# A change to a kernel

A Trainium2 kernel in raw Bass. Each change is traced through the code before it is run; then its result is given, and at the end why.

## The inputs

From the reference program:

~~~python
kernel_name = 'mk_early_fusion_d1_tok_img768_r4_b605f3'
~~~

The reference program's inputs, by name, type and shape:

~~~text
x: float32 [32, 3, 96, 96]
txt: float32 [32, 128, 192]
L0_tok_ln_gamma: float32 [3840]
L0_tok_ln_beta: float32 [3840]
L0_tok_W: float32 [192, 3840]
L0_tok_b: float32 [192]
L0_attn_w_key: float32 [512, 192]
L0_attn_w_value: float32 [512, 192]
L0_attn_w_query: float32 [512, 192]
L0_attn_w_gate: float32 [8, 192]
L0_attn_w_out: float32 [192, 512]
L0_ffn_norm_w: float32 [192]
L0_ffn_router_w: float32 [8, 192]
L0_ffn_gate_w: float32 [8, 384, 192]
L0_ffn_up_w: float32 [8, 384, 192]
L0_ffn_down_w: float32 [8, 192, 384]
~~~

## The kernel

This version passes the check below. Parts that the changes do not touch are left out, as marked.

~~~python
import itertools
from contextlib import ExitStack
import concourse.bass as bass
from concourse import mybir
ALU = mybir.AluOpType
ACT = mybir.ActivationFunctionType
AX = mybir.AxisListType
F32 = mybir.dt.float32
F32R = mybir.dt.float32r
BF16 = mybir.dt.bfloat16
I32 = mybir.dt.int32
U32 = mybir.dt.uint32
P = 128
B = 32
D = 192
DH = 96
GRID = 6
NPATCH = GRID * GRID
CH = 3
PARTS = 5
PFEAT = 16 * 16 * PARTS * CH
SEQ = 164
TQ = 4
TILES = SEQ // TQ
PTILES = NPATCH // TQ
CHUNK = 16
TEXT0 = 2 * CHUNK
HEAD_S = 3 * CHUNK
CT_TILES = CHUNK // TQ
CHUNKS = -(-SEQ // CHUNK)
NH = 8
DK = 64
SPAD = CHUNKS * CHUNK
NE = 8
DE = 384
FC = DE // P
# ... lines 37 to 44 left out
WRITE = 0.1
C_KEY, C_TOK = 0, CHUNKS
C_MASK = C_TOK + TILES
C_STAT = C_MASK + CHUNK
# ... lines 49 to 51 left out
C_PAD = C_DEST + TILES
# ... lines 53 to 55 left out
C_ONE = C_PICK + CHUNK
C_ALL = C_ONE + 2
WCOLS = 30
# ... lines 59 to 72 stand in the diff
class Steps:
    def __init__(self, eng, sem):
        self.eng, self.sem, self.base, self.n = eng, sem, 0, 0
# ... lines 76 to 83 left out
    def link(self, ins):
        self.mark(ins)
        self.wait()
def build(nc, pixels, bands, text, W, bias, attn_w, par, norm_w, router_w, gu_w, down_w, consts, out):
    with ExitStack() as ctx:
        ctx.enter_context(nc.allow_non_contiguous_dma("small transposed parameters"))
        base0 = nc.sbuf_base + (-nc.sbuf_base) % 64
        top = [base0]
        def at(name, shape, dt, offset):
            return nc.alloc_sbuf_tensor_at(name, shape, dt, offset=offset)
# ... lines 94 to 103 left out
        def sem(name):
            return ctx.enter_context(nc.semaphore(name))
# ... lines 106 to 108 left out
        r_gh = room(2 * 2 * NH * D * 4)
        imgT = at("imgT", [P, 8, 4, CH, P], F32, r_w)
        band = [at(f"band{i}", [P, CH, 16, 64], F32, r_w + 49152 + 12288 * i) for i in range(2)]
        wraw = at("wraw", [P, WCOLS, D], F32, r_gh)
        aw = at("aw", [P, 3584], F32, r_gh)
        wkT = aw[0:DH, 0:1024].rearrange("p (m f) -> p m f", m=2)
        wvT = aw[0:DH, 1024:2048].rearrange("p (m f) -> p m f", m=2)
        wq = aw[:, 2048:2816].rearrange("p (c d) -> p c d", d=D)
        woT = aw[:, 2816:3584].rearrange("p (c d) -> p c d", d=D)
        x0 = at("x0", [P, D], F32, r_gh + 14336)
        x0n = at("x0n", [P, D], F32, r_gh + 15104)
        x0T = at("x0T", [DH, 2, SPAD], F32, r_gh + 15872)
        sqjunk = at("sqjunk", [P, CH, 16, 32], BF16, r_gh + 17280 + 1536)
        k0T, v0T = (at(n, [P, 4, SPAD], F32, r_gh + 17280 + 2816 * i) for i, n in enumerate(("k0T", "v0T")))
        r_wd = r_w + NE * 3 * 2 * DE * 4
        wa = at("wa", [P, NE * 3 * 2 * DE], F32R, r_w)
# ... lines 125 to 131 stand in the diff
        biasr = at("biasr", [1, D], F32, r_kv + 20096)
        rowsb = at("rowsb", [2, 2, D], F32, r_kv + 20864)
        keysT = at("keysT", [DH, 2, CHUNKS, P], F32, r_kv)
        valsT = at("valsT", [DH, 2, CHUNKS, P], F32, r_kv + 2 * CHUNKS * P * 4)
        hres = at("hres", [P, TILES * D], F32, r_hres)
        sm = at("sm", [P, 512], F32, r_gh + 4096)
        arow = [at(f"arow{i}", [P, D], F32, r_gh + 6144 + 768 * i) for i in range(2)]
        crow = [at(f"crow{i}", [P, XC], F32, r_gh + 7680 + 800 * i) for i in range(2)]
        xfd = [at(f"xf{p}", [P, CT_TILES, DROW], F32, r_gh + 9280 + 3136 * p) for p in range(XBUF)]
        r_ffn = r_kv
        xh = [at(f"xh{i}", [P, 2 * P], F32R, r_ffn + 1024 * i) for i in range(2)]
        xl = [at(f"xl{i}", [P, 2 * P], F32R, r_ffn + 2048 + 1024 * i) for i in range(2)]
# ... lines 144 to 151 left out
        top[0] = r_gh
# ... lines 153 to 161 left out
        top[0] = r_fix
        cst = sb("cst", [P, C_ALL])
        ident = sb("ident", [P, P])
        ltri = sb("ltri", [P, P], BF16)
        onesb = sb("onesb", [P, P], BF16)
        scb = sb("scb", [P, 2, D])
        sumwb, constb = scb[:, 0, :], scb[:, 1, :]
        onesf = sb("onesf", [P, P])
        qpar = sb("qpar", [P, Q_ALL])
        wgR = qpar[0:DH, Q_GATE:Q_NORM].rearrange("p (m f) -> p m f", m=2)
        nwab = qpar[:, Q_NORM:Q_GB]
# ... lines 173 to 181 left out
        sd2 = sb("sd2", [P, 48])
# ... lines 183 to 191 left out
        rs = sb("rs", [P, CHUNKS, 2, 4])
# ... lines 193 to 202 left out
        tmp = [at(f"tmp{i}", [P, D], F32, r_xT0 + 2048 + 768 * i) for i in range(2)]
# ... lines 204 to 214 left out
        bank = [ctx.enter_context(nc.psum_tensor(f"bank{i}", [P, 512], F32)) for i in range(5)]
# ... lines 216 to 220 left out
        s_attw, s_cst, s_par, s_bias, s_txt, s_x0 = (sem(n) for n in (
            "attn_weights_in", "consts_in", "params_in", "bias_in", "text_in", "batch0_in"))
# ... lines 223 to 230 stand in the diff
        s_wprep, s_row, s_rowm, s_spread, s_rowout = (sem(n) for n in (
            "patch_weights_ready", "row_mm", "rows_masked", "row_spread", "row_out"))
        s_router = sem("router_centred")
        s_sq = sem("squares")
        s_pat, s_patout, s_pv, s_psd = sem("patch_mm"), sem("patch_read"), sem("patch_var"), sem("patch_std")
        s_ptok = sem("patch_tokens")
        s_v0, s_sd0, s_x0n, s_x0t, s_x0T = (sem(n) for n in ("var0", "std0", "x0_norm", "x0T_mm", "x0T_out"))
# ... lines 238 to 245 stand in the diff
        s_rt, s_rows = sem("rows_mm"), sem("rows_out")
        s_o, s_h2, s_z, s_nu, s_ns, s_st0 = (sem(n) for n in (
# ... lines 248 to 250 left out
        s_scat = [[sem(f"scattered{p}_{j}") for j in range(4)] for p in range(XBUF)]
        s_hi, s_lo, s_cnt = sem("expert_high"), sem("expert_low"), sem("counts_ready")
# ... lines 253 to 262 left out
        s_yg = [sem(f"results_in{i}") for i in range(-(-TILES // GROUP))]
        s_fin, s_out = sem("final_ready"), [sem("out_stored_sp"), sem("out_stored_act")]
        out_q = out.rearrange("b (n q) d -> q b n d", q=TQ)
        hres3 = hres.rearrange("p (n d) -> p n d", d=D)
        block = ctx.enter_context(nc.Block())
        def seat(h):
            return NH // 2 * (h % 2) + h // 2
# ... lines 270 to 284 left out
        def nt(c):
            return min(CT_TILES, TILES - CT_TILES * c)
        def scattered(c):
# ... lines 288 to 296 stand in the diff
                          ydram[2 * P * t:2 * P * (t + n), :].rearrange("(n p k) d -> p n (k d)", p=P, k=2)
                          ).then_inc(s_yg[t // GROUP], 16)
        def store_results(eng, side):
            for t in range(0, TILES, GROUP):
                n = min(GROUP, TILES - t)
                eng.wait_ge(s_fin, t + n)
                for q in (2 * side, 2 * side + 1):
                    eng.dma_start(out_q[q][:, t:t + n, :], hres3[32 * q:32 * q + 32, t:t + n, :]).then_inc(s_out[side], 16)
        @block.sync
        def _(sp):
            for i in range(2):
                sp.dma_start(wraw[:, 15 * i:15 * i + 15, :], W[:, 15 * i:15 * i + 15, :]).then_inc(s_wraw[i], 16)
            for i in range(2):
# ... lines 310 to 337 stand in the diff
                n = sp.value_load(cti[0:1, 1, e:e + 1], min_val=0, max_val=TILES * P)
                sp.dma_start(disp[bass.ds(n + e * REGION, P), :], zrow[:]).then_inc(s_zf, 16)
            sp.wait_ge(s_zf, 16 * (NE + 1))
            sp.wait_ge(s_tab, 1)
            for p in range(XBUF):
                for j in range(4):
                    n = len([c for c in range(p, CHUNKS, XBUF) if 4 * c + j < TILES])
                    sp.wait_ge(s_scat[p][j], 32 * n)
            def load_slot(s, b, first=False):
                if not first:
                    sp.wait_ge(s_xst, s - 1)
                    sp.wait_ge(s_dest, s - 1)
                row = sp.value_load(tab[0:1, 0, bass.ds(s, 1)], min_val=0, max_val=NE * REGION)
                sp.dma_start(xs[b][:, 0:D], disp[bass.ds(row, P), 0:D]).then_inc(s_xs[b], 16)
                sp.dma_start(xs[b][:, D:2 * P + 3], disp[bass.ds(row, P), D1:DROW]).then_inc(s_xs[b], 16)
# ... lines 353 to 359 left out
            for b in range(2):
                sp.wait_ge(s_ys[b], 16 * ((SLOTS + 1 - b) // 2))
# ... lines 362 to 364 left out
            for side in range(2):
                sp.wait_ge(s_out[side], 16 * 2 * -(-TILES // GROUP))
        @block.scalar
        def _(act):
# ... lines 369 to 375 left out
            def square(out, src, k):
                nc.scalar.activation(out, src, ACT.Square, accum_out=sc[:, k // 12, k % 12:k % 12 + 1]).then_inc(s_sq, 1)
                act.wait_ge(s_sq, next(square_n))
            def squares(p):
                i, j = p // 3, p % 3
                lines = (0, 1) if i == 0 else (i + 1,)
                if j == 0:
                    for b in lines:
                        act.wait_ge(s_band[b], 16)
                for b in lines:
# ... lines 386 to 391 stand in the diff
            def std_text(g):
                a, b = LN_GROUPS[g]
                act.wait_ge(s_v1, g + 1)
                nc.scalar.activation(std1[:, a:b], mvt[:, a:b, 1], ACT.Sqrt, bias=cst[:, C_EPS:C_EPS + 1]).then_inc(s_sd1, 1)
            def add_norm(g):
                act.wait_ge(s_r1, g + 1)
                for t in range(*LN_GROUPS[g]):
# ... lines 399 to 434 stand in the diff
                act.wait_ge(s_t, 2 * c + half + 1)
                if c >= 2:
                    act.wait_ge(s_nu, c - 1)
                w = P * min(2, nt(c) - 2 * half)
                nc.scalar.copy(xT[c % 2][:, :, 256 * half:256 * half + w],
                               bank[1][0:DH, :].rearrange("p (m s) -> p m s", m=2)[:, :, 0:w]).then_inc(s_xT, 1)
            for g in range(2):
                act.wait_ge(s_kv, 2 * NH + NH + g - 1)
                nc.scalar.copy(keysT[:, :, 0:3, 64 * g:64 * g + 64],
                               bank[4 + g][0:DH, 0:384].rearrange("p (m c s) -> p m c s", m=2, c=3)).then_inc(s_kvout, 1)
            xT_out(0, 0)
            xT_out(0, 1)
            def rows(c):
# ... lines 448 to 450 left out
                nc.scalar.activation(crow[c % 2][:], bank[7][:, D:D + XC], ACT.Copy,
                                     scale=kgate[:, c:c + 1]).then_inc(s_rows, 1)
                nc.scalar.copy(arow[c % 2][:], bank[7][:, 0:D]).then_inc(s_rows, 1)
# ... lines 454 to 463 left out
            def norm2(c):
                act.wait_ge(s_s2, c + 1)
                n, x = nt(c), c % XBUF
                if c >= XBUF:
                    for j in range(n):
                        act.wait_ge(s_scat[x][j], scattered(c))
                nc.scalar.copy(xfd[x][:, 0:n, D + 1:DROW],
                               cst[:, C_DEST + 4 * c:C_DEST + 4 * c + n].unsqueeze(2).to_broadcast([P, n, 2]))
                nc.scalar.copy(xfd[x][:, 0:n, D], idxf[:, 8 * c:8 * c + 2 * n].rearrange("p (j k) -> p j k", k=2)[:, :, 0])
                for j in range(n):
                    nc.scalar.activation(xfd[c % XBUF][:, j, 0:D], hres3[:, 4 * c + j, :], ACT.Identity,
                                         scale=rs[:, c, 1, j:j + 1], bias=bb[:, c, 1, j:j + 1]).then_inc(s_xf, 1)
            def add_norm2(c):
                for j in range(nt(c)):
# ... lines 478 to 499 stand in the diff
            for c in range(CHUNKS):
                if c + 1 < CHUNKS:
                    xT_out(c + 1, 0)
                for n in turn_units(2 * c):
# ... lines 504 to 510 stand in the diff
                for n in turn_units(2 * c + 1):
                    high(n)
                if c + 2 < CHUNKS:
                    rows(c + 2)
# ... lines 515 to 520 stand in the diff
                if "x" in parts:
                    act.wait_ge(s_xst, k + 3)
                    nc.scalar.copy(xh[b][:], bank[5][:, 0:2 * P]).then_inc(s_xh, 1)
                if "s" in parts:
                    act.wait_ge(s_gu, k + 2)
                    nc.scalar.activation(sg[1 - b][:], bank[2 * (1 - b)][:, 0:DE], ACT.Silu).then_inc(s_sg, 1)
                if "h" in parts:
                    act.wait_ge(s_ht, k + 1)
                    nc.scalar.copy(hth[b][:], bank[4][:, 0:DE]).then_inc(s_hth, 1)
                if "t" in parts:
# ... lines 531 to 534 left out
                    nc.scalar.copy(ylo[o][:], bank[6 + o][:, D:2 * D]).then_inc(s_ylo, 1)
# ... lines 536 to 541 left out
            nc.scalar.activation(top8[:, 0:8 * TILES], top8[:, 0:8 * TILES], ACT.Exp).then_inc(s_exp, 1)
            store_results(act, 1)
        @block.gpsimd
        def _(pool):
            pool.memset(onesf[:], 1.0).then_inc(s_pool, 1)
            pool.memset(ident[:], 0.0).then_inc(s_pool, 1)
            pool.memset(onesb[:], 1.0).then_inc(s_pool, 1)
# ... lines 549 to 578 left out
        def _(pe):
# ... lines 580 to 582 left out
                    pe.wait_ge(s_wraw[k // 15], 16)
                pe.matmul(bank[4][0:2, 0:D], gb[:, k, :], wraw[:, k, :], start=(k == 0), stop=False)
# ... lines 585 to 590 stand in the diff
                    pe.wait_ge(s_wprep, 1)
# ... lines 592 to 602 stand in the diff
            pe.wait_ge(s_rowm, 1)
            pe.matmul(bank[4][:, 0:2 * D], onesf[0:2, :], rowsb[:].rearrange("p k d -> p (k d)"), start=True, stop=True
                      ).then_inc(s_spread, 1)
            pe.wait_ge(s_cons, 1)
            pe.wait_ge(s_router, 1)
# ... lines 608 to 620 stand in the diff
                return ins
            def values_of(h, m, which):
                o = 64 * (h % 2)
                return ((wq, k0T), (woT, v0T))[which][0][o:o + 64, h // 2, DH * m:DH * m + DH]
# ... lines 625 to 631 stand in the diff
                    for o in range(2):
                        ins = pe.matmul(bank[4 + 2 * (hp % 2) + o][0:DH, w * m:w * m + w], values_of(2 * hp + o, m, which),
                                        (k0T, v0T)[which][64 * o:64 * o + 64, hp, TEXT0:SPAD], start=True, stop=True)
                        if m:
                            ins.then_inc(s_kv, 1)
            def head_kv(which, hp):
                for m in range(2):
                    for o in range(2):
                        ins = pe.matmul(bank[4 + 2 * which + o][0:DH, 192 * m:192 * m + 192].rearrange(
                                            "p (c f) -> p c f", c=3)[:, :, CHUNK * hp:CHUNK * hp + CHUNK],
                                        values_of(2 * hp + o, m, which), (k0T, v0T)[which][64 * o:64 * o + 64, hp, 0:HEAD_S],
# ... lines 643 to 660 stand in the diff
                pe.matmul(bank[2][0:DH, o[0]:o[1]], onesf[:, 0:DH], selr[:, 1].rearrange("p n q -> p (n q)"),
                          start=True, stop=False)
# ... lines 663 to 685 stand in the diff
                if c or half:
                    pe.wait_ge(s_xT, 2 * c + half)
                for jj, t in enumerate(tiles):
                    for m in range(2):
                        ins = pe.transpose(bank[1][0:DH, 256 * m + P * jj:256 * m + P * jj + P],
                                           hres3[:, t, DH * m:DH * m + DH], ident[:])
                ins.then_inc(s_t, 1)
            def rows(c):
                if c:
                    pe.wait_ge(s_rows, 2 * c)
                for k in range(4):
                    pe.transpose(bank[7][:, DH * k:DH * k + DH], (keysT, valsT)[k // 2][:, k % 2, c, :], ident[0:DH, 0:DH])
# ... lines 698 to 716 left out
            def ranks(c):
# ... lines 718 to 720 left out
                pe.matmul(o, onesb[:], ecs[:, :, 0:nt(c)], start=False, stop=True).then_inc(s_pf, 1)
            def state(c):
                pe.wait_ge(s_ns, c + 1)
                for m in range(2):
                    ins = pe.matmul(bank[4][0:DH, XC * m:XC * m + XC], arow[c % 2][:, DH * m:DH * m + DH], crow[c % 2][:],
                                    start=False, stop=True, skip_group_check=True)
                ins.then_inc(s_nu, 1)
# ... lines 728 to 734 stand in the diff
            pe.wait_ge(s_st0, 1)
# ... lines 736 to 741 stand in the diff
                    pe.wait_ge(s_z, c)
                if c >= 2:
                    pe.wait_ge(s_pos, c - 1)
# ... lines 745 to 750 stand in the diff
                    past(c, 1)
                    last = present(c, 1)
                last.then_inc(s_o, 1)
# ... lines 754 to 759 stand in the diff
                    present(c, 2)
# ... lines 761 to 763 left out
                    state(c)
# ... lines 765 to 770 stand in the diff
            pe.wait_ge(s_pos, CHUNKS)
            pe.matmul(bank[6][:, RK + 64:RK + 64 + NE], onesb[:], ecs[:, :, nt(CHUNKS - 1)], start=True, stop=True
# ... lines 773 to 778 stand in the diff
                pe.reg_load(gate_reg[b], tab[0:1, 1, b:b + 1])
                pe.reg_load(down_reg[b], tab[0:1, 1, b:b + 1])
            def step(k, b, parts="xght"):
                if "x" in parts:
# ... lines 783 to 785 left out
                    for m in range(2):
                        ins = pe.transpose(bank[5][:, P * m:P * m + P], xs[b][:, P * m:P * m + P], ident[:])
                    ins.then_inc(s_xst, 1)
                if "g" in parts:
# ... lines 790 to 792 left out
                    for which in range(2):
                        high, low, rest = (wa[:, bass.ds(e * (6 * DE) + 2 * DE * r + DE * which, DE)] for r in range(3))
                        acc = bank[2 * o + which][:, 0:DE]
# ... lines 796 to 808 left out
                if "t" in parts:
# ... lines 810 to 812 left out
                    for c in range(FC):
                        both = bass.ds(e * (FC * 2 * D) + c * 2 * D, 2 * D)
                        high = bass.ds(e * (FC * 2 * D) + c * 2 * D, D)
# ... lines 816 to 826 left out
        def _(v):
# ... lines 828 to 831 left out
            for dr in range(-1, 3):
                if dr in (-1, 1):
                    v.wait_ge(s_wraw[(dr + 1) // 2], 16)
# ... lines 835 to 851 left out
            v.tensor_tensor(rowsb[:], bank[4][0:2, 0:D].unsqueeze(1).to_broadcast([2, 2, D]),
                            ident[0:2, 0:2].unsqueeze(2).to_broadcast([2, 2, D]), ALU.mult).then_inc(s_rowm, 1)
# ... lines 854 to 857 left out
            v.tensor_scalar(rw8[:], rw8[:], rwm[:], None, ALU.subtract).then_inc(s_router, 1)
# ... lines 859 to 862 left out
            st.mark(v.memset(rs[:], 1.0))
# ... lines 864 to 867 left out
            v.memset(x0T[:], 0.0).then_inc(s_zpad, 1)
# ... lines 869 to 871 left out
            router = bank[7][0:DH, 0:2 * NE].rearrange("p (m e) -> p m e", m=2)
            for i in range(2):
# ... lines 874 to 883 stand in the diff
                st.link(v.tensor_reduce(var, sc[:, j, 3 * i + 1:3 * i + 5], AX.X, ALU.add))
                st.link(v.tensor_tensor(q, mean, mean, ALU.mult))
                st.link(v.tensor_scalar(var, var, 1.0 / PFEAT, LN_EPS, ALU.mult, ALU.add))
                v.tensor_tensor(sd2[:, 16 + p:17 + p], var, q, ALU.subtract).then_inc(s_pv, 1)
# ... lines 888 to 901 stand in the diff
                for t in tiles:
                    st.mark(v.bn_stats(stats[:, t - at, :], hres3[:, t, :]))
                st.wait_apart()
                for t in tiles:
                    ins = v.bn_aggr(mvt[:, t, :], stats[:, t - at, :])
                return ins
            def stats1(g):
                a, b = LN_GROUPS[g]
                if g == 0:
                    v.wait_ge(s_txt, 16)
                bn1(range(a, b), a).then_inc(s_v1, 1)
            def scale1(g):
# ... lines 914 to 916 left out
                st.mark(v.reciprocal(rstd1[:, a:b], std1[:, a:b]))
                st.link(v.tensor_scalar(den1[:, a:b], std1[:, a:b], 1.0, None, ALU.add))
                st.mark(v.tensor_scalar(a1[:, a:b], rstd1[:, a:b], 1.0, None, ALU.add))
                v.scalar_tensor_tensor(out=b1[:, a:b], in0=mvt[:, a:b, 0], scalar=-1.0, in1=rstd1[:, a:b],
# ... lines 921 to 928 stand in the diff
                    scale1(p - 1)
                if p == 4:
# ... lines 931 to 934 left out
                    v.wait_ge(s_attw, 16)
                    st.link(v.tensor_reduce(wqm[:], wq, AX.X, ALU.add))
                    st.link(v.tensor_scalar(wqm[:], wqm[:], 1.0 / D, None, ALU.mult))
                    v.tensor_tensor(wq, wq, wqm[:].unsqueeze(2).to_broadcast([P, 4, D]), ALU.subtract).then_inc(s_wqc, 1)
                if p == 5:
                    v.wait_ge(s_sd0, 1)
# ... lines 941 to 976 stand in the diff
            v.tensor_tensor(kgate[:], kgate[:], cst[:, C_KEY:C_KEY + CHUNKS], ALU.mult).then_inc(s_kgr, 1)
            for g in range(2):
                v.wait_ge(s_kv, 3 * NH + NH + g - 1)
                v.tensor_copy(valsT[:, :, 0:3, 64 * g:64 * g + 64],
                              bank[6 + g][0:DH, 0:384].rearrange("p (m c s) -> p m c s", m=2, c=3)).then_inc(s_vvout, 1)
            v.wait_ge(s_kvout, NH + 2)
            v.memset(bank[4][0:DH, 0:2 * XC], 0.0).then_inc(s_st0, 1)
            st.wait()
            def mask(c):
                w = P * nt(c)
                v.wait_ge(s_sc, c + 1)
                v.tensor_tensor(sm[:, 0:w].rearrange("p (t b) -> p t b", b=B),
                                bank[0][:, 0:w].rearrange("p (t b) -> p t b", b=B),
                                cst[:, C_MASK:C_MASK + TQ * nt(c)].unsqueeze(2).to_broadcast([P, TQ * nt(c), B]),
                                ALU.mult).then_inc(s_sm, 1)
            def residual(c):
                for j in range(nt(c)):
# ... lines 994 to 996 left out
                    v.scalar_tensor_tensor(out=hres3[:, n, :], in0=pair4[:, j // 2, j % 2, 0:D], scalar=aD[:, n:n + 1],
                                           in1=hres3[:, n, :], op0=ALU.mult, op1=ALU.add).then_inc(s_h2, 1)
# ... lines 999 to 1013 left out
            def picks(c):
# ... lines 1015 to 1034 left out
                v.tensor_tensor_scan(ecs[:].rearrange("p e j -> p (e j)"), smask[:].rearrange("p e j -> p (e j)"),
                                     eb[:].rearrange("p e j -> p (e j)"), 0.0, ALU.mult, ALU.add).then_inc(s_e, 1)
                v.wait_ge(s_e, c + 1)
            def places(c):
# ... lines 1039 to 1042 left out
                st.link(v.tensor_tensor(ohm[:, 0:16 * n].rearrange("p (j k e) -> p j k e", k=2, e=NE),
                                        oh[:, 0:16 * n].rearrange("p (j k e) -> p j k e", k=2, e=NE),
                                        bank[6][:, RK:RK + NE * n].rearrange("p (e j) -> p j e", e=NE).unsqueeze(2)
                                        .to_broadcast([P, n, 2, NE]), ALU.mult))
# ... lines 1047 to 1050 left out
                v.scalar_tensor_tensor(out=posu[x][:, 0:2 * n], in0=fi, scalar=float(REGION), in1=rk,
                                       op0=ALU.mult, op1=ALU.add).then_inc(s_pos, 1)
            def scale2(c):
                n = nt(c)
                v.wait_ge(s_sd2, c + 1)
                st.link(v.reciprocal(rs[:, c, :, 0:n], sq[:, :, 0:n]))
                st.mark(v.tensor_scalar(a2[:, c, 0:n], rs[:, c, 0, 0:n], 1.0, None, ALU.add))
# ... lines 1058 to 1079 stand in the diff
                    low(n)
                residual(c)
# ... lines 1082 to 1087 left out
                for n in turn_units(2 * c + 1):
                    low(n)
# ... lines 1090 to 1116 left out
            def step(k, b, parts="xght"):
                if "x" in parts:
# ... lines 1119 to 1124 left out
                    v.tensor_tensor(xl[b][:], bank[5][:, 0:2 * P], xh[b][:].bitcast(F32), ALU.subtract).then_inc(s_xlo, 1)
                if "g" in parts:
                    o = 1 - b
                    v.wait_ge(s_sg, k + 2)
                    v.tensor_tensor(hh[o][:], sg[o][:], bank[2 * o + 1][:, 0:DE], ALU.mult).then_inc(s_hh, 1)
                if "h" in parts:
                    v.wait_ge(s_hth, k + 1)
                    v.tensor_tensor(htl[b][:], bank[4][:, 0:DE], hth[b][:].bitcast(F32), ALU.subtract).then_inc(s_htl, 1)
# ... lines 1133 to 1143 left out
            v.tensor_tensor(t3, t3, esum[:].unsqueeze(2).to_broadcast([P, TILES, 8]), ALU.subtract).then_inc(s_w, 1)
# ... lines 1145 to 1149 left out
            v.wait_ge(s_upd, TILES)
# ... lines 1151 to 1168 left out
def shape_constants():
# ... lines 1170 to 1179 left out
    for k in range(24):
        dr, s = k // 6 - 1, k // 3 % 2
# ... lines 1182 to 1206 left out
        for dr in range(-1, 3):
# ... lines 1208 to 1257 left out
~~~

## The check

Each version is built for the chip and then run in the instruction-level simulator with its race detector on. The run must end, and the outputs must be finite and agree with the reference within bounds. A version can fail by a data race, a semaphore race, a deadlock, NaN or inf, wrong values, a read of memory that it has not written, or a refusal by the build. The simulator fills memory that was never written with NaN and refuses most reads of bytes that still belong to an earlier tile.

## Change 1, to the kernel above

~~~diff
--- before.py
+++ after.py
@@ -59,14 +59,16 @@
 Q_GATE, Q_NORM, Q_GB = 0, 2 * P, 2 * P + 2
 Q_ALL = Q_GB + 2 * WCOLS
 EARLY = (0, 1, 2, 5, 6)
+LATE = (3, 4, 7, 8)
 DROW = D + 3
 TOKENS = B * SEQ
 GROUP = 4
 XC = D + NE
 AC = XC + NE
 DOWN_UNITS = 4
-UNITS = DOWN_UNITS + 3 * NE
-RING = 3
+UNITS = DOWN_UNITS + 2 * NE
+PATCH_BANK = (0, 1, 5, 6)
+PROJ_BANK = (4, 7, 2, 3)
 LN_GROUPS = ((9, 17), (17, 25), (25, 33), (33, 41), (0, 9))
 XBUF = 3
 TURNS = 2 * CHUNKS
@@ -125,7 +127,7 @@
         wa5 = wa[:].rearrange("p (e r w f) -> p e r w f", e=NE, r=3, w=2)
         wd = at("wd", [P, NE * FC * 2 * D], F32R, r_wd)
         wd4 = wd[:].rearrange("p (g h d) -> p g h d", h=2, d=D)
-        ring = [at(f"ring{i}", [P, DE], F32, r_gh + 18688 + 1536 * i) for i in range(RING)]
+        rest = at("rest", [P, 2, DE], F32R, r_gh + 18688)
         wcT = at("wcT", [P, 24, 193], F32, r_kv)
         rw8 = at("rw8", [NE, D], F32, r_kv + 18560)
         nw8 = at("nw8", [NE, D], F32, r_kv + 19328)
@@ -223,8 +225,7 @@
         s_wraw = [sem(f"patch_weights_in{i}") for i in range(2)]
         s_img = [sem(f"pixels_in{i}") for i in range(4)]
         s_band = [sem(f"band_in{i}") for i in range(4)]
-        s_rawd, s_rawm = sem("raw_down_in"), [sem(f"raw_main_in{e}") for e in range(NE)]
-        s_rawr = [sem(f"raw_rest_in{i}") for i in range(RING)]
+        s_rawd, s_rawe = sem("raw_down_in"), [sem(f"raw_expert_in{e}") for e in range(NE)]
         s_pool = sem("pool_steps")
         s_dve, s_act = sem("dve_steps"), sem("act_steps")
         s_cons = sem("pool_constants")
@@ -238,8 +239,8 @@
         s_wqc, s_rw8, s_h1, s_zpad = sem("queries_centred"), sem("router_in"), sem("text_normed"), sem("pads_zeroed")
         s_rsel, s_pick, s_head = sem("selection_ready"), sem("selection_mm"), sem("selection_out")
         s_k0, s_k0out, s_k0head, s_v0head = (sem(n) for n in ("projection_mm", "projection_out", "key_head_out", "value_head_out"))
-        s_kv, s_kvout, s_vvout, s_g8, s_g8out, s_gs, s_kgr = (sem(n) for n in (
-            "kv_mm", "keys_out", "vals_out", "gate_mm", "gate_out", "gate_picked", "gate_ready"))
+        s_kv, s_kvout, s_vtout, s_vvout, s_g8, s_g8out, s_gs, s_kgr = (sem(n) for n in (
+            "kv_mm", "keys_out", "vals_text_out", "vals_out", "gate_mm", "gate_out", "gate_picked", "gate_ready"))
         s_v1, s_sd1, s_r1 = sem("var1"), sem("std1"), sem("rstd1")
         s_t, s_xT = sem("xT_mm"), sem("xT_out")
         s_sc, s_sm = sem("scores_mm"), sem("scores_masked")
@@ -288,9 +289,10 @@
             return 32 * (c // XBUF)
         def unit(n):
             k = n - DOWN_UNITS
-            return None if k < 0 else (k // 3, k % 3)
+            return None if k < 0 else (k // 2, k % 2)
         def turn_units(t):
-            return range(t * UNITS // TURNS, (t + 1) * UNITS // TURNS)
+            n = UNITS - DOWN_UNITS
+            return range(DOWN_UNITS + t * n // TURNS, DOWN_UNITS + (t + 1) * n // TURNS)
         def load_results(eng, t):
             n = min(GROUP, TILES - t)
             eng.dma_start(yall[:, 2 * D * t:2 * D * (t + n)].rearrange("p (n w) -> p n w", n=n),
@@ -310,28 +312,30 @@
                 sp.dma_start(imgT[:, 2 * i:2 * i + 2], pixels[:, 2 * i:2 * i + 2]).then_inc(s_img[i], 16)
             for i in range(2):
                 sp.dma_start(band[i][:], bands[:, i]).then_inc(s_band[i], 16)
+            sp.dma_start(hres3[:, PTILES:TILES, :], text).then_inc(s_txt, 16)
             sp.dma_start(imgT[:, 4:6], pixels[:, 4:6]).then_inc(s_img[2], 16)
-            sp.dma_start(hres3[:, PTILES:TILES, :], text).then_inc(s_txt, 16)
             sp.wait_ge(s_wprep, 1)
             sp.wait_ge(s_row, 1)
             for q in range(TQ):
                 sp.dma_start(x0[32 * q:32 * q + 32, :], text[32 * q]).then_inc(s_x0, 16)
+            sp.dma_start(aw[:], attn_w).then_inc(s_attw, 16)
+            sp.wait_ge(s_sq, 12)
+            sp.dma_start(band[0][:], bands[:, 2]).then_inc(s_band[2], 16)
             sp.dma_start(imgT[:, 6:8], pixels[:, 6:8]).then_inc(s_img[3], 16)
-            sp.dma_start(aw[:], attn_w).then_inc(s_attw, 16)
-            for i in range(2):
-                sp.wait_ge(s_sq, 12 + 9 * i)
-                sp.dma_start(band[i][:], bands[:, 2 + i]).then_inc(s_band[2 + i], 16)
+            sp.dma_start(wd4[:, :, 1, :].bitcast(F32), down_w).then_inc(s_rawd, 16)
+            def load_expert(e):
+                sp.dma_start(wa5[:, e, 1].bitcast(F32), gu_w[0:P, e]).then_inc(s_rawe[e], 16)
+                for half in range(2):
+                    sp.dma_start(wa5[64 * half:64 * half + 64, e, 2].bitcast(F32), gu_w[P:D, e]).then_inc(s_rawe[e], 16)
+            sp.wait_ge(s_sq, 21)
+            sp.dma_start(band[1][:], bands[:, 3]).then_inc(s_band[3], 16)
+            sp.wait_ge(s_pat, 6)
+            for e in range(2):
+                load_expert(e)
+            sp.wait_ge(s_pat, PTILES)
             sp.wait_ge(s_sq, 30)
-            sp.wait_ge(s_pat, PTILES)
-            sp.dma_start(wd4[:, :, 1, :].bitcast(F32), down_w).then_inc(s_rawd, 16)
-            for e in range(NE):
-                sp.dma_start(wa5[:, e, 1].bitcast(F32), gu_w[0:P, e]).then_inc(s_rawm[e], 16)
-            sp.wait_ge(s_kv, 4 * NH)
-            for r in range(2 * NE):
-                if r >= RING:
-                    sp.wait_ge(s_lo, DOWN_UNITS + 3 * ((r - RING) // 2) + (r - RING) % 2 + 2)
-                for half in range(2):
-                    sp.dma_start(ring[r % RING][64 * half:64 * half + 64, :], gu_w[P:D, r // 2, r % 2]).then_inc(s_rawr[r % RING], 16)
+            for e in range(2, NE):
+                load_expert(e)
             sp.dma_start(disp[NE * REGION:NE * REGION + P, :], zrow[:]).then_inc(s_zf, 16)
             sp.wait_ge(s_cnt, 1)
             for e in range(NE):
@@ -386,6 +390,29 @@
                     square(sqjunk[:], band[b % 2][:, :, :, 16 * j:16 * j + 32], 12 * j + 3 * b + 1)
                 square(sqjunk[:, :, 0:8, 0:16], band[i % 2][:, :, 8:16, 16 * j + 8:16 * j + 24], 12 * j + 3 * i + 2)
                 square(sqjunk[:, :, 0:8, 0:16], band[(i + 1) % 2][:, :, 0:8, 16 * j + 8:16 * j + 24], 12 * j + 3 * i + 3)
+            def projection(n):
+                act.wait_ge(s_k0, n + 1)
+                to = (k0T, v0T)[n // 2]
+                nc.scalar.copy(to[:, 2 * (n % 2):2 * (n % 2) + 2, TEXT0:SPAD],
+                               bank[PROJ_BANK[n]][:, 0:2 * (SPAD - TEXT0)].rearrange("p (k s) -> p k s", k=2)).then_inc(s_k0out, 1)
+            def high(n):
+                if unit(n) is None:
+                    if n == 0:
+                        act.wait_ge(s_rawd, 16)
+                    g = slice(6 * n, 6 * n + 6)
+                    ins = nc.scalar.copy(wd4[:, g, 0, :], wd4[:, g, 1, :].bitcast(F32))
+                else:
+                    e, k = unit(n)
+                    if k == 0:
+                        act.wait_ge(s_rawe[e], 48)
+                        ins = nc.scalar.activation(wa5[:, e, 0], wa5[:, e, 1].bitcast(F32), ACT.Copy, scale=nwab[:, 0:1])
+                    else:
+                        if e:
+                            act.wait_ge(s_lo, n - 1)
+                        nc.scalar.activation(rest[64:P], wa5[64:P, e, 2].bitcast(F32), ACT.Copy, scale=nwab[64:P, 1:2])
+                        both = wa5[0:64, e, 2]
+                        ins = nc.scalar.activation(both, both.bitcast(F32), ACT.Copy, scale=nwab[0:64, 1:2])
+                ins.then_inc(s_hi, 1)
             act.wait_ge(s_wprep, 1)
             act.wait_ge(s_row, 1)
             squares(0)
@@ -399,36 +426,36 @@
                     nc.scalar.activation(hres3[:, t, :], hres3[:, t, :], ACT.Identity, scale=a1[:, t:t + 1],
                                          bias=b1[:, t:t + 1]).then_inc(s_h1, 1)
             for p in range(9):
+                act.wait_ge(s_pv, p + 1)
+                nc.scalar.activation(sd2[:, p:p + 1], sd2[:, 16 + p:17 + p], ACT.Sqrt).then_inc(s_psd, 1)
                 if p + 1 < 9:
                     squares(p + 1)
-                act.wait_ge(s_pv, p + 1)
-                nc.scalar.activation(sd2[:, p:p + 1], sd2[:, 16 + p:17 + p], ACT.Sqrt).then_inc(s_psd, 1)
                 if p < 4:
                     std_text(p)
                 if 0 < p < 5:
                     add_norm(p - 1)
-                if p == 5:
+                if p == 4:
                     act.wait_ge(s_v0, 1)
                     nc.scalar.activation(sx[:, 0:1], mv0[:, 1:2], ACT.Sqrt, bias=cst[:, C_EPS:C_EPS + 1]).then_inc(s_sd0, 1)
-            def projection(n):
-                act.wait_ge(s_k0, n + 1)
-                to = (k0T, v0T)[n // 2]
-                nc.scalar.copy(to[:, 2 * (n % 2):2 * (n % 2) + 2, TEXT0:SPAD],
-                               bank[4 + n][:, 0:2 * (SPAD - TEXT0)].rearrange("p (k s) -> p k s", k=2)).then_inc(s_k0out, 1)
-            def keys(h):
+                if p in (5, 6):
+                    for n in (2 * p - 10, 2 * p - 9):
+                        high(n)
+                if p == 7:
+                    for n in range(4):
+                        projection(n)
+            def text_out(to, h, done):
+                nc.scalar.copy(to[:, :, 2:CHUNKS, CHUNK * seat(h):CHUNK * seat(h) + CHUNK],
+                               bank[4 + h % 4][0:DH, 0:2 * (SPAD - TEXT0)].rearrange("p (m c s) -> p m c s", m=2, s=CHUNK)
+                               ).then_inc(done, 1)
+            for h in range(NH):
                 act.wait_ge(s_kv, h + 1)
-                nc.scalar.copy(keysT[:, :, 2:CHUNKS, CHUNK * seat(h):CHUNK * seat(h) + CHUNK],
-                               bank[4 + h % 4][0:DH, 0:2 * (SPAD - TEXT0)].rearrange("p (m c s) -> p m c s", m=2, s=CHUNK)
-                               ).then_inc(s_kvout, 1)
-            for n in range(4):
-                projection(n)
+                text_out(keysT, h, s_kvout)
             std_text(4)
             for h in range(NH):
-                keys(h)
+                act.wait_ge(s_kv, NH + h + 1)
+                text_out(valsT, h, s_vtout)
             act.wait_ge(s_pick, 1)
             add_norm(4)
-            act.wait_ge(s_k0, 5)
-            nc.scalar.copy(k0T[:, :, 0:HEAD_S], bank[4][:, 0:4 * HEAD_S].rearrange("p (k s) -> p k s", k=4)).then_inc(s_k0head, 1)
             act.wait_ge(s_gs, 1)
             nc.scalar.activation(kgate[:], gsum[:], ACT.Sigmoid).then_inc(s_g8out, 1)
             def xT_out(c, half):
@@ -478,22 +505,6 @@
                     t = hres3[:, 4 * c + j, :]
                     nc.scalar.activation(t, t, ACT.Identity, scale=a2[:, c, j:j + 1],
                                          bias=bb[:, c, 0, j:j + 1]).then_inc(s_upd, 1)
-            def high(n):
-                if unit(n) is None:
-                    if n == 0:
-                        act.wait_ge(s_rawd, 16)
-                    g = slice(6 * n, 6 * n + 6)
-                    ins = nc.scalar.copy(wd4[:, g, 0, :], wd4[:, g, 1, :].bitcast(F32))
-                else:
-                    e, k = unit(n)
-                    if k == 0:
-                        act.wait_ge(s_rawm[e], 16)
-                        ins = nc.scalar.activation(wa5[:, e, 0], wa5[:, e, 1].bitcast(F32), ACT.Copy, scale=nwab[:, 0:1])
-                    else:
-                        r = 2 * e + k - 1
-                        act.wait_ge(s_rawr[r % RING], 32 * (r // RING + 1))
-                        ins = nc.scalar.activation(wa5[:, e, 2, k - 1], ring[r % RING][:], ACT.Copy, scale=nwab[:, 1:2])
-                ins.then_inc(s_hi, 1)
             act.wait_ge(s_kgr, 1)
             rows(0)
             rows(1)
@@ -504,7 +515,7 @@
                     high(n)
                 if c + 1 < CHUNKS and nt(c + 1) > 2:
                     xT_out(c + 1, 1)
-                if c:
+                if c > 1:
                     norm2(c - 1)
                 if c + 1 < CHUNKS:
                     state_out(c + 1)
@@ -515,6 +526,8 @@
                 if c:
                     add_norm2(c - 1)
                 std2(c)
+                if c == 0:
+                    norm2(0)
             norm2(CHUNKS - 1)
             add_norm2(CHUNKS - 1)
             def step(k, b, parts="xsht"):
@@ -585,6 +598,9 @@
             pe.wait_ge(s_cst, 16)
             pe.wait_ge(s_bias, 16)
             pe.matmul(bank[4][0:2, 0:D], cst[0:1, C_ONE:C_ONE + 2], biasr[:], start=False, stop=True).then_inc(s_row, 1)
+            def warm(n):
+                for _ in range(n):
+                    pe.matmul(bank[3][:], onesb[:], onesb[:].unsqueeze(1).to_broadcast([P, 4, P]), start=True, stop=True)
             def patch(p):
                 i, j = p // 3, p % 3
                 if p == 0:
@@ -592,11 +608,11 @@
                     pe.wait_ge(s_img[0], 16)
                 if j == 0:
                     pe.wait_ge(s_img[i + 1], 16)
-                if p >= 2:
-                    pe.wait_ge(s_patout, p - 1)
+                if p >= 4:
+                    pe.wait_ge(s_patout, p - 3)
                 for k in range(24):
                     dr, s, c = k // 6, k // 3 % 2, k % 3
-                    ins = pe.matmul(bank[p % 2][:, 0:193], imgT[:, 2 * i + dr, j + s, c, :], wcT[:, k, :],
+                    ins = pe.matmul(bank[PATCH_BANK[p % 4]][:, 0:193], imgT[:, 2 * i + dr, j + s, c, :], wcT[:, k, :],
                                     start=(k == 0), stop=(k == 23))
                 ins.then_inc(s_pat, 1)
             patch(0)
@@ -608,13 +624,6 @@
             for m in range(2):
                 ins = pe.transpose(bank[7][0:DH, NE * m:NE * m + NE], rw8[:, DH * m:DH * m + DH], ident[0:NE, 0:NE])
             ins.then_inc(s_spread, 1)
-            for p in range(1, 8):
-                patch(p)
-            pe.wait_ge(s_x0n, 1)
-            for m in range(2):
-                ins = pe.transpose(bank[2][0:DH, P * m:P * m + P], x0n[:, DH * m:DH * m + DH], ident[:])
-            ins.then_inc(s_x0t, 1)
-            patch(8)
             def project(dst, w, hp, a, b):
                 for m in range(2):
                     ins = pe.matmul(dst, w[:, m, P * hp:P * hp + P], x0T[:, m, a:b], start=(m == 0), stop=(m == 1))
@@ -625,7 +634,7 @@
             def text_kv(which, hp):
                 w = SPAD - TEXT0
                 if hp >= 2:
-                    pe.wait_ge((s_kvout, s_vvout)[which], 2 * hp - 2)
+                    pe.wait_ge((s_kvout, s_vtout)[which], 2 * hp - 2)
                 elif which:
                     pe.wait_ge(s_kvout, 2 * hp + 6)
                 for m in range(2):
@@ -643,18 +652,27 @@
                                         start=True, stop=True)
                         if m:
                             ins.then_inc(s_kv, 1)
+            for p in range(1, 7):
+                patch(p)
+            pe.wait_ge(s_x0n, 1)
+            for m in range(2):
+                ins = pe.transpose(bank[2][0:DH, P * m:P * m + P], x0n[:, DH * m:DH * m + DH], ident[:])
+            ins.then_inc(s_x0t, 1)
+            patch(7)
             pe.wait_ge(s_attw, 16)
             pe.wait_ge(s_x0T, 1)
             for n in range(4):
                 w = SPAD - TEXT0
                 for k in range(2):
-                    ins = project(bank[4 + n][:, w * k:w * k + w], (wkT, wvT)[n // 2], 2 * (n % 2) + k, TEXT0, SPAD)
+                    ins = project(bank[PROJ_BANK[n]][:, w * k:w * k + w], (wkT, wvT)[n // 2], 2 * (n % 2) + k, TEXT0, SPAD)
                 ins.then_inc(s_k0, 1)
+            patch(8)
+            pe.wait_ge(s_patout, 8)
             pe.wait_ge(s_wqc, 1)
-            for hp in range(4):
-                if hp < 2:
-                    pe.wait_ge(s_k0out, 2 * hp + 2)
-                text_kv(0, hp)
+            pe.wait_ge(s_k0out, 4)
+            for which in range(2):
+                for hp in range(4):
+                    text_kv(which, hp)
             pe.wait_ge(s_rsel, 1)
             for m in range(2):
                 o = (NPATCH * m, NPATCH * m + NPATCH)
@@ -663,23 +681,26 @@
                 for n in range(PTILES):
                     ins = pe.matmul(bank[2][0:DH, o[0] + TQ * n:o[0] + TQ * n + TQ], hres3[:, n, DH * m:DH * m + DH],
                                     selr[:, 0, n, :], start=False, stop=(n == PTILES - 1))
+                    if n % 3 == 2:
+                        warm(1)
             ins.then_inc(s_pick, 1)
-            for hp in range(4):
-                if hp == 2:
-                    pe.wait_ge(s_head, 1)
-                    for m in range(2):
-                        ins = pe.matmul(bank[3][:, 0:SPAD], wgR[:, m, :], x0T[:, m, :], start=(m == 0), stop=(m == 1))
-                    ins.then_inc(s_g8, 1)
-                text_kv(1, hp)
+            warm(2)
+            pe.wait_ge(s_head, 1)
+            for m in range(2):
+                ins = pe.matmul(bank[3][:, 0:SPAD], wgR[:, m, :], x0T[:, m, :], start=(m == 0), stop=(m == 1))
+            ins.then_inc(s_g8, 1)
             for which in range(2):
-                pe.wait_ge(s_vvout, 6 + 2 * which)
+                pe.wait_ge(s_vtout, 6 + 2 * which)
                 for hp in range(4):
                     ins = project(bank[4 + 2 * which][:, HEAD_S * hp:HEAD_S * hp + HEAD_S], (wkT, wvT)[which], hp, 0, HEAD_S)
                 ins.then_inc(s_k0, 1)
+            pe.wait_ge(s_gs, 1)
+            warm(2)
             for which in range(2):
                 pe.wait_ge((s_k0head, s_v0head)[which], 1)
                 for hp in range(4):
                     head_kv(which, hp)
+                    warm(1)
             def turn(c, half):
                 tiles = range(4 * c + 2 * half, 4 * c + min(nt(c), 2 * half + 2))
                 pe.wait_ge(s_h1, 32 + min(9, tiles[-1] + 1))
@@ -728,7 +749,7 @@
             turn(0, 0)
             turn(0, 1)
             pe.wait_ge(s_kvout, NH + 2)
-            pe.wait_ge(s_vvout, NH + 2)
+            pe.wait_ge(s_vvout, 2)
             rows(0)
             scores(0)
             rows(1)
@@ -736,6 +757,7 @@
             for c in range(CHUNKS):
                 if c + 1 < CHUNKS:
                     turn(c + 1, 0)
+                warm(1)
                 pe.wait_ge(s_ns, c + 1)
                 pe.wait_ge(s_rows, 2 * c + 2)
                 if c:
@@ -745,6 +767,7 @@
                 past(c, 0)
                 if c:
                     ranks(c - 1)
+                warm(1)
                 pe.wait_ge(s_sm, c + 1)
                 last = present(c, 0)
                 if nt(c) > 2:
@@ -754,6 +777,7 @@
                 if c + 1 < CHUNKS and nt(c + 1) > 2:
                     turn(c + 1, 1)
                 if nt(c) > 2:
+                    warm(1)
                     if c:
                         pe.wait_ge(s_pos, c)
                     past(c, 2)
@@ -765,6 +789,7 @@
                 if c + 2 < CHUNKS:
                     rows(c + 2)
                 if c + 1 < CHUNKS:
+                    warm(1)
                     scores(c + 1)
             pe.wait_ge(s_pos, CHUNKS - 1)
             ranks(CHUNKS - 1)
@@ -773,6 +798,7 @@
                       ).then_inc(s_cread, 1)
             pe.wait_ge(s_lo, UNITS)
             pe.wait_ge(s_tab, 1)
+            warm(16)
             gate_reg = [pe.alloc_register(f"gate_expert{b}") for b in range(2)]
             down_reg = [pe.alloc_register(f"down_expert{b}") for b in range(2)]
             for b in range(2):
@@ -874,10 +900,10 @@
                 st.mark(v.tensor_copy(nst[i][:, :, XC:AC], router))
             v.tensor_copy(rwsc[:], router).then_inc(s_ns, 1)
             st.link(v.tensor_copy(zrow[:, D + 1:DROW], cst[:, C_PAD:C_PAD + 2]))
+            mean, var, q, rs_ = (sd2[:, 25 + k:26 + k] for k in range(4))
             def patch_out(p):
                 i, j = p // 3, p % 3
-                acc = bank[p % 2]
-                mean, var, q, rs = (sd2[:, 25 + k:26 + k] for k in range(4))
+                acc = bank[PATCH_BANK[p % 4]]
                 v.wait_ge(s_pat, p + 1)
                 v.wait_ge(s_sq, 4 * min(p + 1, 3) + 3 * max(0, p - 2))
                 st.mark(v.tensor_scalar(mean, acc[:, D:D + 1], -1.0 / PFEAT, None, ALU.mult))
@@ -888,14 +914,17 @@
                 t = tmp[p % 2]
                 v.scalar_tensor_tensor(out=t[:], in0=sumwb, scalar=mean, in1=acc[:, 0:D],
                                        op0=ALU.mult, op1=ALU.add).then_inc(s_patout, 1)
+            def patch_norm(p):
+                i, j = p // 3, p % 3
+                t = tmp[p % 2]
                 v.wait_ge(s_patout, p + 1)
                 v.wait_ge(s_psd, p + 1)
-                st.link(v.reciprocal(rs, sd2[:, p:p + 1]))
+                st.link(v.reciprocal(rs_, sd2[:, p:p + 1]))
                 for q4 in range(4):
                     tt = GRID * (3 * (q4 // 2) + i) + 3 * (q4 % 2) + j
                     a, o = 32 * q4, 32 * (tt % TQ)
                     ins = v.scalar_tensor_tensor(out=hres3[o:o + 32, tt // TQ, :], in0=t[a:a + 32, :],
-                                                 scalar=rs[a:a + 32, :], in1=constb[a:a + 32, :],
+                                                 scalar=rs_[a:a + 32, :], in1=constb[a:a + 32, :],
                                                  op0=ALU.mult, op1=ALU.add)
                 ins.then_inc(s_ptok, 1)
             def bn1(tiles, at):
@@ -921,8 +950,21 @@
                                        op0=ALU.mult, op1=ALU.mult).then_inc(s_r1, 1)
                 st.link(v.reciprocal(den1[:, a:b], den1[:, a:b]))
                 st.mark(v.tensor_tensor(aD[:, a:b], den1[:, a:b], cst[:, C_TOK + a:C_TOK + b], ALU.mult))
+            def low(n):
+                v.wait_ge(s_hi, n + 1)
+                if unit(n) is None:
+                    raw = wd4[:, 6 * n:6 * n + 6, 1, :]
+                    ins = v.tensor_tensor(raw, raw.bitcast(F32), wd4[:, 6 * n:6 * n + 6, 0, :].bitcast(F32), ALU.subtract)
+                else:
+                    e, k = unit(n)
+                    a, raw, top = (0, wa5[:, e, 1], wa5[:, e, 0]) if k == 0 else (64, wa5[64:P, e, 2], rest[64:P])
+                    ins = v.scalar_tensor_tensor(out=raw, in0=raw.bitcast(F32), scalar=nwab[a:P, k:k + 1],
+                                                 in1=top.bitcast(F32), op0=ALU.mult, op1=ALU.subtract)
+                ins.then_inc(s_lo, 1)
             for p in range(9):
                 patch_out(p)
+                if p:
+                    patch_norm(p - 1)
                 if p < 4:
                     stats1(p)
                 if 0 < p < 5:
@@ -941,36 +983,33 @@
                     st.link(v.reciprocal(sx[:, 2:3], sx[:, 0:1]))
                     v.wait_ge(s_v0, 1)
                     v.tensor_scalar(x0n[:], x0[:], mv0[:, 0:1], sx[:, 2:3], ALU.subtract, ALU.mult).then_inc(s_x0n, 1)
+                if p in (5, 6):
+                    for n in (2 * p - 10, 2 * p - 9):
+                        low(n)
+                if p == 6:
                     v.wait_ge(s_ptok, 6)
                     st.mark(bn1(EARLY, 0))
-                if p == 7:
                     v.wait_ge(s_x0t, 1)
                     v.wait_ge(s_zpad, 1)
                     v.tensor_copy(x0T[:, :, NPATCH:SEQ].rearrange("p m (n q) -> p m q n", q=TQ),
                                   bank[2][0:DH, 0:2 * P].rearrange("p (m q n) -> p m q n", m=2, q=TQ)).then_inc(s_x0T, 1)
+            patch_norm(8)
             v.wait_ge(s_ptok, PTILES)
             st.wait()
-            bn1([t for t in range(PTILES) if t not in EARLY], 0).then_inc(s_v1, 1)
+            bn1(LATE, 0).then_inc(s_v1, 1)
             scale1(4)
             v.wait_ge(s_r1, 5)
             sel = cst[:, C_SEL:C_SEL + TQ].unsqueeze(1).to_broadcast([P, PTILES, TQ])
             st.mark(v.tensor_tensor(selr[:, 0], sel, rstd1[:, 0:PTILES].unsqueeze(2).to_broadcast([P, PTILES, TQ]), ALU.mult))
             v.tensor_tensor(selr[:, 1], sel, b1[:, 0:PTILES].unsqueeze(2).to_broadcast([P, PTILES, TQ]), ALU.mult).then_inc(s_rsel, 1)
-            def vals(h):
-                v.wait_ge(s_kv, NH + h + 1)
-                v.tensor_copy(valsT[:, :, 2:CHUNKS, CHUNK * seat(h):CHUNK * seat(h) + CHUNK],
-                              bank[4 + h % 4][0:DH, 0:2 * (SPAD - TEXT0)].rearrange("p (m c s) -> p m c s", m=2, s=CHUNK)
-                              ).then_inc(s_vvout, 1)
             v.wait_ge(s_pick, 1)
             v.tensor_copy(x0T[:, :, 0:NPATCH], bank[2][0:DH, 0:2 * NPATCH].rearrange("p (m s) -> p m s", m=2)).then_inc(s_head, 1)
-            for h in range(4):
-                vals(h)
             v.wait_ge(s_g8, 1)
             st.link(v.tensor_tensor(gpick[:], bank[3][:, 0:SPAD].rearrange("p (c s) -> p c s", s=CHUNK),
                                     cst[:, C_PICK:C_PICK + CHUNK].unsqueeze(1).to_broadcast([P, CHUNKS, CHUNK]), ALU.mult))
             v.tensor_reduce(gsum[:], gpick[:], AX.X, ALU.add).then_inc(s_gs, 1)
-            for h in range(4, NH):
-                vals(h)
+            v.wait_ge(s_k0, 5)
+            v.tensor_copy(k0T[:, :, 0:HEAD_S], bank[4][:, 0:4 * HEAD_S].rearrange("p (k s) -> p k s", k=4)).then_inc(s_k0head, 1)
             v.wait_ge(s_k0, 6)
             v.tensor_copy(v0T[:, :, 0:HEAD_S], bank[6][:, 0:4 * HEAD_S].rearrange("p (k s) -> p k s", k=4)).then_inc(s_v0head, 1)
             v.wait_ge(s_g8out, 1)
@@ -1058,22 +1097,6 @@
                 v.scalar_tensor_tensor(out=bb[:, c, :, 0:n], in0=mv2[:, 0:n, 0].unsqueeze(1).to_broadcast([P, 2, n]),
                                        scalar=-1.0, in1=rs[:, c, :, 0:n], op0=ALU.mult, op1=ALU.mult).then_inc(s_s2, 1)
                 v.wait_ge(s_s2, c + 1)
-            def low(n):
-                v.wait_ge(s_hi, n + 1)
-                if unit(n) is None:
-                    raw = wd4[:, 6 * n:6 * n + 6, 1, :]
-                    ins = v.tensor_tensor(raw, raw.bitcast(F32), wd4[:, 6 * n:6 * n + 6, 0, :].bitcast(F32), ALU.subtract)
-                else:
-                    e, k = unit(n)
-                    if k == 0:
-                        raw = wa5[:, e, 1]
-                        ins = v.scalar_tensor_tensor(out=raw, in0=raw.bitcast(F32), scalar=nwab[:, 0:1],
-                                                     in1=wa5[:, e, 0].bitcast(F32), op0=ALU.mult, op1=ALU.subtract)
-                    else:
-                        both = wa5[64:P, e, 2, k - 1, :]
-                        ins = v.scalar_tensor_tensor(out=both, in0=ring[(2 * e + k - 1) % RING][64:P, :], scalar=nwab[64:P, 1:2],
-                                                     in1=both.bitcast(F32), op0=ALU.mult, op1=ALU.subtract)
-                ins.then_inc(s_lo, 1)
             mask(0)
             for c in range(CHUNKS):
                 for n in turn_units(2 * c):
~~~

### Trace

1. Hunks in order.
 - Constants: LATE, UNITS 28 to 20, RING dropped, PATCH_BANK, PROJ_BANK.
 - `rest` at r_gh+18688 replaces the ring.
 - s_rawe replaces s_rawm and s_rawr; s_vtout is added.
 - `unit` and `turn_units` cover two units per expert.
 - SP order: text, aw, band 0, pixels 6:8, down weights, experts 0 and 1 after s_pat 6, the rest after s_pat 9 and s_sq 30.
 - ScalarE: std before squares, units 0..3 at p=5,6, projections at p=7, value text copies, norm2(0) moved to c=0.
 - TensorE: four patch banks, projections before patch 8, merged text_kv, warm matmuls in bank 3.
 - VectorE: patch_out split from patch_norm, low() changed, k0T head copy moved here.

2. Patch banks. Patch p writes PATCH_BANK[p%4]: 0,1,5,6,0,1,5,6,0. Patch 4 waits s_patout 1, patch 7 waits 4, patch 8 waits 5; each value is the read of patch p-4. Later users: text_kv hp=0 writes banks 4 and 5, hp=1 banks 6 and 7. Could they meet an unread patch 6 or 7? `pe.wait_ge(s_patout, 8)` covers both. Patch 8 in bank 0 is read long before scores.

3. Projection banks 4,7,2,3. Bank 2 holds the x0n transpose, read by the copy that raises s_x0T, which TensorE awaits. Banks 4 and 7 were read earlier in VectorE's queue than that copy: the spread rows and the router copies. `pe.wait_ge(s_k0out, 4)` then precedes text_kv, the pick in bank 2 and the warms in bank 3.

4. Split of patch_out. At p=2, patch_out(2) writes tmp[0] after patch_norm(0) ran at p=1; patch_norm(1) reads tmp[1]. At p=8, tmp[0] was last read by patch_norm(6) at p=7. patch_norm(p) waits s_patout p+1, so its tmp is written. Only one engine raises that semaphore, in order. mean, var and q are consumed within patch_out; rs_ is linked before use. The overwrites of tmp, mean and rs_ are write-after-read on one strict FIFO engine; the Trainium skill's VectorE page warns about read-after-write without a semaphore, and each such read here has its link or wait.

5. Early chain, checked for a cycle. ScalarE p waits s_pv p+1, then does squares(p+1); patch_out(p+1) needs just those. p=4: ScalarE waits s_v0, which by its use sits in VectorE's p=4 block (lines 931 to 934 are left out); VectorE waits s_sd0 at p=5. p=5: VectorE low(0) waits s_hi 1, ScalarE high(0) waits s_rawd; SP issues that load after s_sq 12 with nothing later in front. squares(6) needs band 3, which follows s_sq 21, reached at ScalarE p=4. p=6: ptok 6 comes from patch_norm(5), just run; s_x0t follows patch 6, which needs patout 3. x0T then lets the projections go, ScalarE p=7 copies them, patch 8 follows, and ScalarE p=8 gets s_pv 9. No cycle.

6. Are the SP loads too early? imgT takes 8 rows of 6144 bytes; experts 0 and 1 take bytes 0..18432 of r_w, rows 0..2. After s_pat 6 only i=2 remains, reading rows 4..7. Experts 2 and up reach the bands at 49152 and wait s_pat 9 and s_sq 30. Down weights start at r_w+73728, just where band[1] ends. band[0] reload after s_sq 12 replaces line 0, used only for i=0; band[1] after 21 replaces line 1. aw overlays wraw, behind s_wprep and s_row as x0 is.

7. r_gh overlays. k0T is 17280..20096 and v0T 20096..22912; sqjunk is 18816..21888. Projection at p=7 comes after squares(8) in the same iteration, and each square waits for itself. rest is 18688..21760 and overlaps both k0T and v0T: can high(5) write it while head_kv still reads v0T? Before turn units, xT_out(0,0) waits s_t, raised by a TensorE transpose issued after every head_kv; the TensorE page states that matmuls complete in program order. xfd's slots end at 9280+3*3136 = 18688, so it does not overlap rest.

8. Unit arithmetic. UNITS is 4+16 = 20. Turn 0 is empty, turn 1 is unit 4, turn 2 unit 5, turn 21 ends at 20. Units 0..3 run at p=5,6 on both engines, six of 24 groups each. s_lo reaches 20 for `pe.wait_ge(s_lo, UNITS)`. Unit 5 (e=0,k=1): s_rawe 48 was met at unit 4, three DMAs of 16. rest[64:P] gets the rounded value, partitions 0:64 are scaled in place, and low subtracts rest from raw*scale on 64:P; this gives high rows below and residual rows above, as the ring did. nwab column 1 was already applied to both halves. Unit 7 waits s_lo 6, meaning low(5) is done with rest; low(5) lies at least two turns back, so no cycle. Scalar and tensors all start at partition 64.

9. text_kv. Keys raise s_kv to 8, values to 16, head keys 24, head values 32; the ScalarE waits h+1, NH+h+1 and 23+g agree. which=1, hp=0 waits kvout 6, so heads 4 and 5 have left banks 4 and 5. hp=2 waits vtout 2. Head projection in bank 4 waits vtout 6 (head 4 needs 5), bank 6 waits 8. std_text(4) between key and value copies needs v1 5, from patch_norm(8) and bn1(LATE), independent of value text. LATE is the complement of EARLY. s_vvout now counts 2, and rows(0) also has vtout 8 behind it. keysT overlays wcT, but its first copy follows a matmul issued after patch 8.

10. Moved k0T head copy. VectorE waits s_k0 5; that matmul follows all text_kv reads of columns 32:48. s_k0head then gates head_kv, and bank 4 is read before being reused.

11. Warm matmuls. Output 512 fp32 fills one bank; operands are bf16 ones, 4x128 columns with a broadcast step; head_kv already pairs a 3-D output with a 2-D input. Does bank 3 have a reader at those times? Gate rows are written after the pick warms, and `pe.wait_ge(s_gs, 1)` precedes the next warm. In the chunk loop, printed users are banks 0, 1, 4, 6, 7; the definition of pair4 is left out. Two tiles of 208 columns put RK's remainder in bank 6, and the s_pos wait before past(c, 2) fits a pair of 5 and 6. Bank 3 returns at the gate steps, on the same engine.

12. norm2(0) moved behind std2(0). It waits s_s2 1, from scale2(0), which needs s_sd2 1, raised just before. If scale2(0) followed low(5) on VectorE, ScalarE would block before high(5). The position is left out (lines 1090 to 1116). For the last chunk the same order, std2 then norm2, already holds, and all of ScalarE's chunk 0 work precedes the new call. Loop c=1 skips it, c=2 does norm2(1), so each runs once and add_norm2(0) still follows norm2(0).

13. Weighing: no printed line yields a fault. The riskiest new access is rest over k0T and v0T, closed by xT_out's wait on s_t; the remaining doubts are where scale2(0) sits and which banks pair4 holds. The forecast is a pass.

Verdict before the run: it passes the check (chance of passing: 80 in 100).

### Result

The version failed with a data race.

~~~text
RaceCondition: Single-core race (core 0)
WRITE(sd2_119) without proper synchronization with prior op READ(sd2_119) which is DVE instruction #239, but this WRITE is only synchronized with DVE instructions through #238.
Prior Instruction I-3586 : DVE TensorScalarPtr wait:S[dve_steps]>=139 out=[dt.float32@hres_70_set+252480:[[7872, 32], [1, 192]]] in=[dt.float32@tmp1_141_set:[[192, 32], [1, 192]], dt.float32@sd2_119_set+28:[[48, 32], [1, 1]], dt.float32@scb_108_set+192:[[384, 32], [1, 192]]] op0=AluOpType.mult reverse0=False op1=AluOpType.add reverse1=False apply_transpose=False is_tensor_scalar_addr=False is_scalar_tensor_tensor=True is_tensor_tensor_scan=False negate_second_output=False 
Current Instruction I-3592 : DVE Reciprocal wait:S[patch_std]>=9 out=[dt.float32@sd2_119_set+28:[[48, 128], [1, 1]]] in=[dt.float32@sd2_119_set+8:[[48, 128], [1, 1]]]  update:S[dve_steps]++1
~~~

## Trying a fix

The message's current instruction is the Reciprocal that waits patch_std>=9, reads sd2 column 8 and writes column 28: `rs_` in `patch_norm(8)`. The prior one, #239, reads column 28 with tmp1 and writes hres tile 3 at partition 32. For p=7 and q4=0, tt is 13, so it is in `patch_norm(7)`. Step 4 called this overwrite safe by the engine's order; the check demands a completed wait. Inside the loop, `patch_out(p)` and its links lie between two norms. The new call `patch_norm(8)` follows `patch_norm(7)` directly, and its waits on `s_patout` and `s_psd` cover work from before those reads. A repair can wait for norm 7's four reads. Its last instruction raises `s_ptok` to 8, so a wait there is enough; the other norms already have intervening links, as have the writes of `tmp` and `mean`.

~~~diff
--- before.py
+++ after.py
@@ -994,4 +994,5 @@
                     v.tensor_copy(x0T[:, :, NPATCH:SEQ].rearrange("p m (n q) -> p m q n", q=TQ),
                                   bank[2][0:DH, 0:2 * P].rearrange("p (m q n) -> p m q n", m=2, q=TQ)).then_inc(s_x0T, 1)
+            v.wait_ge(s_ptok, PTILES - 1)
             patch_norm(8)
             v.wait_ge(s_ptok, PTILES)
~~~

`PTILES - 1` is 8, raised by the q4=3 instruction of `patch_norm(7)`, which comes earlier in the same queue, so the wait covers #239 and cannot deadlock. No count or byte moves. A second fault could still be hidden: the moved `norm2(0)` depends on where the left-out call of `scale2(0)` sits, and bank 3 on the left-out `pair4`. The printed handoffs of `rest` and `valsT` chunk 2 are ordered through TensorE, so a pass is likely. Chance of passing: 83 in 100.

The patched version passed the check.

The pass confirms that ordering `patch_norm(8)` after the four reads of `patch_norm(7)` satisfies the check; the patched version was not run on a chip. It supplies the wait that the check demands and keeps the whole change. The wait could also stand inside `patch_norm`, as `v.wait_ge(s_ptok, p)` (not run). The pass also ends the stated doubts about `norm2(0)` and bank 3 as far as this check goes.

## Why change 1 failed

The deciding rule comes from the message: for the check, a VectorE overwrite needs a wait or an explicit drain that covers the earlier read. In the passing kernel the normalization ended each `patch_out`, so the links of the next `patch_out` came before the next reciprocal.

On a chip: the VectorE page's held model (a model, no vendor document) starts the reciprocal only after earlier Vector instructions finish, since its input starts in quadrant 0 and the last read started in quadrant 3. By that model only the checker objects (not run).

The trace in hindsight. Step 4 went wrong: "The overwrites of tmp, mean and rs_ are write-after-read on one strict FIFO engine". It took queue order as enough for a write-after-read and cited the skill's warning only for read-after-write.

The step also ran the trips p=2 and p=8 for tmp, but did not list the waits between the last read of `rs_` and its next write, nor look at the call peeled off after the loop. `ins.then_inc(s_ptok, 1)` marks those reads, but in the failing version the first `s_ptok` wait that covers those of `patch_norm(7)`, `v.wait_ge(s_ptok, PTILES)`, comes after `patch_norm(8)`.

Step 13 ranked `rest` as the riskiest access and missed this one. Step 11 inferred which banks pair4 holds, and step 13 rightly kept that as a doubt; the patched version leaves the warm matmuls as they were and passes.

To carry over. When a loop body is split and its second half is delayed by one trip, list the VectorE waits between the last read of each single-buffered scratch column and its next write, including the call peeled off after the loop. Such a wait counts only if it covers that read: the link after the reciprocal of `patch_norm(7)` comes before the reads and does not. For this race detector, VectorE's queue order alone does not close a write-after-read.
